# A change to a kernel

A Trainium2 kernel in Tile for eight cores. Each change is traced through the code before it is run; then its result is given, and at the end why.

## The inputs

From the reference program:

~~~python
kernel_name = 'mk_flamingo_gated_d1_seqx_r4_4456f3'
~~~

The reference program's inputs, by name, type and shape, before any split over the cores:

~~~text
x: bfloat16 [32, 112, 512]
ctx_512: bfloat16 [32, 375, 128]
g_xattn: bfloat16 [1]
g_ffn: bfloat16 [1]
L0_xattn_Wq: bfloat16 [2048, 512]
L0_xattn_w_kc_q: bfloat16 [16, 128, 384]
L0_xattn_w_kc_kv: bfloat16 [16, 128, 128]
L0_xattn_W_qr: bfloat16 [16, 384, 64]
L0_xattn_W_kr: bfloat16 [16, 128, 64]
L0_xattn_Wo: bfloat16 [512, 2048]
L0_ffn_w1: bfloat16 [2048, 512]
L0_ffn_w2: bfloat16 [512, 2048]
~~~

## The kernel

This version passes the check below.

~~~python
import contextlib
import numpy as np
import concourse.bass as bass
import concourse.tile as tile
from concourse import mybir
BF = mybir.dt.bfloat16
F32 = mybir.dt.float32
F16 = mybir.dt.float16
I16 = mybir.dt.int16
I32 = mybir.dt.int32
AF = mybir.ActivationFunctionType
ALU = mybir.AluOpType
AX = mybir.AxisListType
ALL = [list(range(8))]
C8 = ("core_a", "core_b", "hbm")
B, S, L, D, DC, H, CQ, R = 4, 112, 375, 512, 128, 16, 384, 64
T = B * S
HID = 2048
MAGIC = 1536.0
LAG = 4
SUM_LO, SUM_HI = 1e-25, 1e25
def input_shard_spec():
    return {
        "x": (C8, None, None),
        "ctx_512": (C8, None, None),
        "L0_xattn_w_kc_kv": (C8, None, None),
        "L0_xattn_W_qr": (C8, None, None),
        "L0_xattn_W_kr": (C8, None, None),
        "L0_xattn_Wo": (None, C8),
        "L0_ffn_w1": (C8, None),
        "L0_ffn_w2": (C8, None),
    }
def _tables():
    import ml_dtypes
    def rope(length, dim):
        inv = (1.0 / 10000.0 ** (np.arange(0, dim, 2, dtype=np.float32) / np.float32(dim))).astype(np.float32)
        f = np.arange(length, dtype=np.float32)[:, None] * inv[None, :]
        return np.repeat(np.sin(f), 2, -1), np.repeat(np.cos(f), 2, -1)
    sq, cq = rope(S, CQ)
    chunks = [np.arange(0, 128), np.r_[128:192, 320:384], np.arange(192, 320)]
    idx = np.arange(CQ)
    part = (idx + 192) % CQ
    sgn = np.where(idx < 192, 1.0, -1.0)
    sp = sq[:, part] * sgn[None, :]
    cos = np.stack([cq[:, c].T for c in chunks], 1)
    sin = np.stack([sp[:, c].T for c in chunks], 1)
    qt = np.stack([cos, sin], 1).astype(ml_dtypes.bfloat16)
    sk, ck = rope(L, DC)
    sks = sk * np.where(np.arange(DC) < 64, -1.0, 1.0)[None, :]
    kt = np.stack([ck.reshape(125, 3, DC), sks.reshape(125, 3, DC)], 1).astype(ml_dtypes.bfloat16)
    return qt, kt, np.eye(128).astype(ml_dtypes.bfloat16)
def kernel(tc, ins, outs):
    nc = tc.nc
    out = outs[0]
    qt_np, kt_np, id_np = _tables()
    qt_d = nc.inline_tensor(qt_np.reshape(128, -1), name="qrope_tab")
    kt_d = nc.inline_tensor(kt_np.reshape(125, -1), name="krope_tab")
    id_d = nc.inline_tensor(id_np, name="ident_tab")
    PS = bass.MemoryType.PSUM
    V, A, G, PE = nc.vector, nc.scalar, nc.gpsimd, nc.tensor
    with contextlib.ExitStack() as es:
        const = es.enter_context(tc.tile_pool(name="const", bufs=1))
        pA = es.enter_context(tc.tile_pool(name="psA", bufs=4, space=PS))
        pB = es.enter_context(tc.tile_pool(name="psB", bufs=2, space=PS))
        pC = es.enter_context(tc.tile_pool(name="psC", bufs=2, space=PS))
        def psA(shape, dt=F32):
            return pA.tile(shape, dt, name="pa_t", tag="a")
        def psB(shape, dt=F32):
            return pB.tile(shape, dt, name="pb_t", tag="b")
        def psC(shape, dt=F32):
            return pC.tile(shape, dt, name="pc_t", tag="c")
        pa_cm = tc.tile_pool(name="pa", bufs=1)
        pa = pa_cm.__enter__()
        pw_cm = tc.tile_pool(name="pwq", bufs=1)
        pwq = pw_cm.__enter__()
        wqr = pa.tile([128, 2, 3, R], BF, name="wqr")
        for hh in range(2):
            A.dma_start(out=wqr[:, hh, :, :], in_=ins["L0_xattn_W_qr"][hh].rearrange("(c p) r -> p c r", p=128))
        wkr = pa.tile([128, 2, R], BF, name="wkr")
        A.dma_start(out=wkr[:], in_=ins["L0_xattn_W_kr"].rearrange("h d r -> d h r"))
        ident = const.tile([128, 128], BF, name="ident")
        nc.sync.dma_start(out=ident[:], in_=id_d[:, :])
        xt = const.tile([S, B, D], BF, name="xt")
        xv = ins["x"].rearrange("b p d -> p b d")
        nc.sync.dma_start(out=xt[:, 0:2], in_=xv[:, 0:2])
        nc.sync.dma_start(out=xt[:, 2:4], in_=xv[:, 2:4])
        wq = [pwq.tile([128, 4, D], BF, name=f"wq{i}", tag=f"s{i}") for i in range(4)]
        wqv = ins["L0_xattn_Wq"].rearrange("(h p) d -> p h d", p=128)
        wkq = [pa.tile([128, 4, CQ], BF, name=f"wkq{i}") for i in range(4)]
        wkqv = ins["L0_xattn_w_kc_q"].rearrange("h k q -> k h q")
        wkc = [pa.tile([128, 4, 2, 64], BF, name=f"wkc{i}") for i in range(4)]
        qtab = pa.tile([128, 2, 3, S], BF, name="qtab")
        ctx = pa.tile([125, B, 3, DC], BF, name="ctx")
        ktab = pa.tile([125, 2, 3, DC], BF, name="ktab")
        def load_w(i):
            nc.sync.dma_start(out=wq[i][:], in_=wqv[:, 4 * i:4 * i + 4, :])
            nc.sync.dma_start(out=wkq[i][:], in_=wkqv[:, 4 * i:4 * i + 4, :])
        load_w(0)
        nc.sync.dma_start(out=qtab[:].rearrange("p a b c -> p (a b c)"), in_=qt_d[:, :])
        load_w(1)
        load_w(2)
        load_w(3)
        nc.sync.dma_start(out=ctx[:], in_=ins["ctx_512"].rearrange("b (p c) d -> p b c d", p=125))
        nc.sync.dma_start(out=ktab[:].rearrange("p a b c -> p (a b c)"), in_=kt_d[:, :])
        wo = pwq.tile([128, 4, 256], BF, name="wo", tag="s2")
        nc.sync.dma_start(out=wo[:], in_=ins["L0_xattn_Wo"].rearrange("(c p) k -> p c k", p=128))
        wkv = pa.tile([128, 2, DC], BF, name="wkv")
        nc.sync.dma_start(out=wkv[:], in_=ins["L0_xattn_w_kc_kv"].rearrange("h k d -> k h d"))
        w1 = pwq.tile([128, 2, D], BF, name="w1", tag="s1")
        nc.sync.dma_start(out=w1[:], in_=ins["L0_ffn_w1"].rearrange("(c p) d -> p c d", p=128))
        w2 = pwq.tile([64, HID], BF, name="w2", tag="s0")
        nc.sync.dma_start(out=w2[:], in_=ins["L0_ffn_w2"][:, :])
        gx = const.tile([128, 2], BF, name="gx")
        nc.sync.dma_start(out=gx[:, 0:1], in_=ins["g_xattn"][:].partition_broadcast(128))
        nc.sync.dma_start(out=gx[:, 1:2], in_=ins["g_ffn"][:].partition_broadcast(128))
        mhalf = const.tile([128, 4], F32, name="mhalf")
        G.memset(mhalf[:], -0.5)
        ones = const.tile([128, 128], F32, name="ones")
        G.memset(ones[:], 1.0)
        def gather(dst, src):
            with tc.collective(replica_groups=ALL, shared_outs=[dst], sems=1) as cc:
                (recv,) = cc.sems
                inc = cc.remote_dma_broadcast_einops(dst, src, remote_sem=recv, repeat="R p f -> S p R f")
                cc.wait_inc(recv, inc, acquire=[dst])
        wqrT = pa.tile([64, 2, CQ], BF, name="wqrT")
        pq = psB([64, 2, CQ], BF)
        for hh in range(2):
            for c in range(3):
                PE.transpose(pq[:, hh, c * 128:(c + 1) * 128], wqr[:, hh, c, :], ident[:])
        A.copy(wqrT[:], pq[:])
        wkrT = pa.tile([64, 2, DC], BF, name="wkrT")
        pk = psB([64, 2, DC], BF)
        for hh in range(2):
            PE.transpose(pk[:, hh, :], wkr[:, hh, :], ident[:])
        A.copy(wkrT[:], pk[:])
        m_mine = pa.tile([128, 2, 3, DC], BF, name="m_mine")
        for hh in range(2):
            pm = psB([128, 3, DC])
            rhs = wkrT[:, hh, :]
            PE.matmul(pm[:, 0, :], wqrT[:, hh, 0:128], rhs, start=True, stop=True)
            PE.matmul(pm[:, 2, :], wqrT[:, hh, 192:320], rhs, start=True, stop=True)
            for half in range(2):
                o = half * 64
                PE.matmul(pm[o:o + 64, 1, :], wqrT[:, hh, 128 + half * 192:192 + half * 192], rhs, start=True, stop=True)
            A.copy(m_mine[:, hh, :, :], pm[:])
        m_all = pa.tile([128, 8, 2 * 3 * DC], BF, name="m_all")
        gather(m_all[:], m_mine[:].rearrange("p a b c -> p (a b c)"))
        m4 = m_all[:].rearrange("p r (a b c) -> p r a b c", a=2, b=3)
        mc = pa.tile([128, 8, 2, DC], BF, name="mc")
        st1 = pa.tile([S, B, 6], F32, name="st1")
        mv1 = pa.tile([S, B, 2], F32, name="mv1")
        rs1 = pa.tile([S, B], F32, name="rs1")
        xnT = pa.tile([128, 4, T], BF, name="xnT")
        for b in range(B):
            V.bn_stats(st1[:, b, :], xt[:, b, :])
            V.bn_aggr(mv1[:, b, :], st1[:, b, :])
            if b % 2 == 1:
                V.tensor_scalar(rs1[:, b - 1:b + 1], mv1[:, b - 1:b + 1, 1], 1e-5, None, ALU.add)
                G.tensor_tensor(rs1[:, b - 1:b + 1], rs1[:, b - 1:b + 1], mhalf[:S, 0:2], ALU.pow)
        for b in range(B):
            xn = pa.tile([S, D], BF, name="xn", bufs=2)
            V.tensor_scalar(xn[:], xt[:, b, :], mv1[:, b, 0:1], rs1[:, b:b + 1], ALU.subtract, ALU.mult)
            pt = psC([128, 4, S], BF)
            for c in range(4):
                PE.transpose(pt[:, c, :], xn[:, c * 128:(c + 1) * 128], ident[:S, :S])
            (V.tensor_copy if b % 2 else A.copy)(xnT[:, :, b * S:(b + 1) * S], pt[:])
        wqT = pa.tile([128, 4, H, 128], BF, name="wqT")
        def wq_transpose(i):
            pw = psC([128, 4, 2, 128], BF)
            for hh in range(2):
                h = 2 * i + hh
                for c in range(4):
                    PE.transpose(pw[:, c, hh, :], wq[h // 4][:, h % 4, c * 128:(c + 1) * 128], ident[:])
            (A.copy if i % 2 == 0 else V.tensor_copy)(wqT[:, :, 2 * i:2 * i + 2, :], pw[:])
        def wkc_copy(i):
            G.tensor_copy(wkc[i][:], wkq[i][:].rearrange("p h (a b) -> p h a b", a=2)[:, :, :, 128:192])
        kvr = const.tile([125, B, 3, 130], BF, name="kvr")
        kvT = const.tile([128, B, 3, 125], BF, name="kvT")
        G.memset(kvr[:, :, :, 128:130], 1.0)
        kw = {}
        def kv_rope(b):
            t1 = pa.tile([125, 3, DC], BF, name="t1")
            t2 = pa.tile([125, 3, DC], BF, name="t2")
            V.tensor_tensor(t1[:], ctx[:, b], ktab[:, 0], ALU.mult)
            V.tensor_tensor(t2[:, :, 0:64], ctx[:, b, :, 64:128], ktab[:, 1, :, 0:64], ALU.mult)
            V.tensor_tensor(t2[:, :, 64:128], ctx[:, b, :, 0:64], ktab[:, 1, :, 64:128], ALU.mult)
            V.tensor_tensor(kvr[:, b, :, 0:128], t1[:], t2[:], ALU.add)
            pt = psC([128, 3, 126], BF)
            for c in range(3):
                PE.transpose(pt[:, c, 0:125], kvr[:, b, c, 0:128], ident[:125, :125])
            A.copy(kvT[:, b], pt[:, :, 0:125])
        v_all = const.tile([128, 8, 2 * D], BF, name="v_all")
        f_all = const.tile([128, 8, 2048], BF, name="f_all")
        def prep_v():
            woT = pa.tile([128, 2, D], BF, name="woT")
            pw = psC([128, 2, D], BF)
            for hh in range(2):
                for c in range(4):
                    PE.transpose(pw[:, hh, c * 128:(c + 1) * 128], wo[:, c, hh * 128:(hh + 1) * 128], ident[:])
            A.copy(woT[:], pw[:])
            v_mine = pa.tile([128, 2, D], BF, name="v_mine")
            for hh in range(2):
                pv = psC([128, D])
                PE.matmul(pv[:], wkv[:, hh, :], woT[:, hh, :], start=True, stop=True)
                A.copy(v_mine[:, hh, :], pv[:])
            gather(v_all[:], v_mine[:].rearrange("p a b -> p (a b)"))
        def wquant(src, dst, p, n):
            sc = pa.tile([128, 2], F32, name="wsc")
            V.tensor_reduce(sc[:p, 0:1], src, AX.X, ALU.add, apply_absolute_value=True)
            V.tensor_scalar(sc[:p, 0:1], sc[:p, 0:1], 1.0 / n, 1e-5, ALU.mult, ALU.max)
            V.reciprocal(sc[:p, 1:2], sc[:p, 0:1])
            q16 = pwq.tile([128, HID], F16, name="wq16", tag="s3")
            V.tensor_scalar(q16[:p, :n], src, sc[:p, 1:2], MAGIC, ALU.mult, ALU.add)
            V.tensor_scalar(q16[:p, :n], q16[:p, :n], MAGIC, 1.0, ALU.subtract, ALU.min)
            V.tensor_scalar(dst, q16[:p, :n], -1.0, sc[:p, 0:1], ALU.max, ALU.mult)
        def prep_f():
            f_mine = pwq.tile([128, 2048], BF, name="f_mine", tag="s2")
            w1q = pa.tile([128, 2, D], BF, name="w1q")
            for c in range(2):
                wquant(w1[:, c, :], w1q[:, c, :], 128, D)
            pw = psC([128, 4, 256], BF)
            for c in range(2):
                for d in range(4):
                    PE.transpose(pw[:, d, c * 128:(c + 1) * 128], w1q[:, c, d * 128:(d + 1) * 128], ident[:])
            A.copy(f_mine[:, 0:1024], pw[:].rearrange("p a b -> p (a b)"))
            w2q = pa.tile([64, HID], BF, name="w2q")
            wquant(w2[:], w2q[:], 64, HID)
            pw = psC([128, 16, 64], BF)
            for c in range(16):
                PE.transpose(pw[:, c, :], w2q[:, c * 128:(c + 1) * 128], ident[:64, :64])
            A.copy(f_mine[:, 1024:2048], pw[:].rearrange("p a b -> p (a b)"))
            gather(f_all[:], f_mine[:])
        qkT = const.tile([128, H, T], BF, name="qkT")
        for i in range(4):
            wkc_copy(i)
        for i in range(8):
            if i < 2:
                wq_transpose(i)
        for half in range(2):
            o = 64 * half
            G.tensor_copy(mc[o:o + 64], m4[64 - o:128 - o, :, :, 1, :])
        rp_cm = tc.tile_pool(name="rp", bufs=3)
        rp = rp_cm.__enter__()
        qb_t, pc_t, ps_t, qh_t = {}, {}, {}, {}
        def st_q(h):
            p = psB([128, T])
            for c in range(4):
                PE.matmul(p[:], wqT[:, c, h, :], xnT[:, c, :], start=c == 0, stop=c == 3)
            qh = qh_t[h] = rp.tile([128, T], BF, name="qh")
            A.copy(qh[:], p[:])
        def st_qb(h):
            qh = qh_t.pop(h)
            w, wc = wkq[h // 4], wkc[h // 4]
            qb = rp.tile([128, 3, B, S], BF, name="qb")
            for c, lhs in enumerate((w[:, h % 4, 0:128], wc[:, h % 4].rearrange("p a b -> p (a b)"), w[:, h % 4, 192:320])):
                p = psA([128, T])
                PE.matmul(p[:], lhs, qh[:], start=True, stop=True)
                A.copy(qb[:, c].rearrange("p b s -> p (b s)"), p[:])
            pc = pc_t[h] = rp.tile([128, 3, B, S], BF, name="pc", bufs=LAG + 2)
            ps = ps_t[h] = rp.tile([128, 3, B, S], BF, name="ps", bufs=LAG + 2)
            V.tensor_tensor(pc[:], qb[:], qtab[:, 0].unsqueeze(2).to_broadcast([128, 3, B, S]), ALU.mult)
            V.tensor_tensor(ps[:], qb[:], qtab[:, 1].unsqueeze(2).to_broadcast([128, 3, B, S]), ALU.mult)
            V.tensor_tensor(pc[:, 0], pc[:, 0], ps[:, 2], ALU.add)
            V.tensor_tensor(pc[:, 2], pc[:, 2], ps[:, 0], ALU.add)
        def st_qk(h):
            pc, ps = pc_t.pop(h), ps_t.pop(h)
            p = psC([128, T])
            f2 = lambda ap: ap.rearrange("p b s -> p (b s)")
            ops = [(m4[:, h // 2, h % 2, 0, :], pc[:, 0]), (m4[:, h // 2, h % 2, 1, :], pc[:, 1]),
                   (mc[:, h // 2, h % 2, :], ps[:, 1]), (m4[:, h // 2, h % 2, 2, :], pc[:, 2])]
            for i, (w, r) in enumerate(ops):
                PE.matmul(p[:], w, f2(r), start=i == 0, stop=i == 3)
            A.copy(qkT[:, h, :], p[:])
        tg = const.tile([128, 2], F32, name="tg")
        for i in range(H + LAG + 1):
            if i < H:
                st_q(i)
            if 0 <= i - 1 < H:
                st_qb(i - 1)
            if i % 2 == 0 and 2 + i // 2 < 8:
                wq_transpose(2 + i // 2)
            if 0 <= i - 1 - LAG:
                st_qk(i - 1 - LAG)
            if 6 <= i < 10:
                kv_rope(i - 6)
            if i == 10:
                prep_v()
            if i == 12:
                A.activation(tg[:], gx[:], AF.Tanh)
                prep_f()
        rp_cm.__exit__(None, None, None)
        pw_cm.__exit__(None, None, None)
        pa_cm.__exit__(None, None, None)
        pc_ = es.enter_context(tc.tile_pool(name="pcl", bufs=1, reuse_waits="tile"))
        wk = es.enter_context(tc.tile_pool(name="wk", bufs=2, reuse_waits="tile"))
        ctxT = pc_.tile([128, H, T], BF, name="ctxT")
        x2 = pc_.tile([S, B, D], F32, name="x2")
        rec = pc_.tile([S, B, H], F32, name="rec")
        st2 = pc_.tile([S, B, 6], F32, name="st2")
        mv2 = pc_.tile([S, B, 2], F32, name="mv2")
        am = pc_.tile([S, B, 4], F32, name="am")
        xqT = pc_.tile([128, 4, T], BF, name="xqT")
        ex_t, cn_t = {}, {}
        def at_scores(u):
            b, g = divmod(u, 4)
            ex = ex_t[u] = wk.tile([125, 3, 448], BF, name="ex", bufs=3)
            for c in range(3):
                p = psA([128, 448])
                PE.matmul(p[:125], kvT[:, b, c, :], qkT[:, 4 * g:4 * g + 4, b * S:(b + 1) * S], start=True, stop=True)
                A.activation(ex[:, c, :], p[:125], AF.Exp)
        def at_ctx(u):
            b, g = divmod(u, 4)
            ex = ex_t.pop(u)
            cn = cn_t[u] = wk.tile([S, 4, DC], BF, name="cn", bufs=3)
            for j in range(2):
                p = psB([S, 2, 130])
                for hh in range(2):
                    for c in range(3):
                        o = (2 * j + hh) * S
                        PE.matmul(p[:, hh, 0:129], ex[:, c, o:o + S], kvr[:, b, c, 0:129], start=c == 0, stop=c == 2)
                h0 = 4 * g + 2 * j
                r = rec[:, b, h0:h0 + 2].unsqueeze(2)
                V.reciprocal(r, p[:, :, 128:129])
                V.tensor_tensor(cn[:, 2 * j:2 * j + 2, :], p[:, :, 0:128], r.to_broadcast([S, 2, DC]), ALU.mult)
        def at_tr(u):
            b, g = divmod(u, 4)
            cn = cn_t.pop(u)
            pt = psC([128, 4, S], BF)
            for hh in range(4):
                PE.transpose(pt[:, hh, :], cn[:, hh, :], ident[:S, :S])
            V.tensor_copy(ctxT[:, 4 * g:4 * g + 4, b * S:(b + 1) * S], pt[:])
        def outproj(b):
            po = psC([S, D])
            for h in range(H):
                PE.matmul(po[:], ctxT[:, h, b * S:(b + 1) * S], v_all[:, h // 2, (h % 2) * D:(h % 2 + 1) * D], start=h == 0, stop=h == H - 1)
            V.scalar_tensor_tensor(x2[:, b, :], po[:], tg[:S, 0:1], xt[:, b, :], ALU.mult, ALU.add)
        def ln2(b):
            V.bn_stats(st2[:, b, :], x2[:, b, :])
            V.bn_aggr(mv2[:, b, :], st2[:, b, :])
            V.tensor_scalar(am[:, b, 2:3], mv2[:, b, 1:2], 1e-5, None, ALU.add)
            G.tensor_tensor(am[:, b, 2:3], am[:, b, 2:3], mhalf[:S, 0:1], ALU.pow)
            xc = wk.tile([S, D], F32, name="xc")
            V.tensor_scalar(xc[:], x2[:, b, :], mv2[:, b, 0:1], am[:, b, 2:3], ALU.subtract, ALU.mult)
            V.tensor_reduce(am[:, b, 0:1], xc[:], AX.X, ALU.max, apply_absolute_value=True)
            V.tensor_scalar(am[:, b, 0:1], am[:, b, 0:1], 1e-5, 1.0 / 127.0, ALU.max, ALU.mult)
            V.reciprocal(am[:, b, 1:2], am[:, b, 0:1])
            x16 = wk.tile([S, D], F16, name="x16")
            V.tensor_scalar(x16[:], xc[:], am[:, b, 1:2], MAGIC, ALU.mult, ALU.add)
            xq = wk.tile([S, D], BF, name="xq")
            V.tensor_scalar(xq[:], x16[:], MAGIC, am[:, b, 0:1], ALU.subtract, ALU.mult)
            pt = psB([128, 4, S], BF)
            for c in range(4):
                PE.transpose(pt[:, c, :], xq[:, c * 128:(c + 1) * 128], ident[:S, :S])
            A.copy(xqT[:, :, b * S:(b + 1) * S], pt[:])
        NU = 16
        at_scores(0)
        for u in range(NU + 2):
            if u + 1 < NU:
                at_scores(u + 1)
            if u < NU:
                at_ctx(u)
            if 1 <= u and u - 1 < NU:
                at_tr(u - 1)
            if u >= 5 and (u - 5) % 4 == 0:
                outproj((u - 5) // 4)
                if u < NU + 1:
                    ln2((u - 5) // 4)
            if u == NU - 1:
                dmy = wk.tile([128, 1], F32, name="dmy")
                A.activation(dmy[:], ones[:, 0:1], AF.Gelu_apprx_tanh)
        fl = pc_.tile([S, 4], F32, name="fl")
        rv = rec[:].rearrange("p b h -> p (b h)")
        V.tensor_reduce(fl[:, 0:1], rv, AX.X, ALU.max)
        V.tensor_reduce(fl[:, 1:2], rv, AX.X, ALU.min)
        V.tensor_scalar(fl[:, 2:3], fl[:, 0:1], 1.0 / SUM_LO, None, ALU.is_gt)
        V.tensor_scalar(fl[:, 3:4], fl[:, 1:2], 1.0 / SUM_HI, None, ALU.is_lt)
        pf = psB([128, 2])
        PE.matmul(pf[0:1, :], ones[:S, 0:1], fl[:, 2:4], start=True, stop=True)
        bad_f = pc_.tile([1, 2], F32, name="bad_f")
        bad = pc_.tile([1, 1], I32, name="bad")
        V.tensor_copy(bad_f[:], pf[0:1, :])
        V.tensor_tensor(bad[:], bad_f[:, 0:1], bad_f[:, 1:2], ALU.add)
        engines = (mybir.EngineType.PE, mybir.EngineType.DVE, mybir.EngineType.Activation, mybir.EngineType.Pool, mybir.EngineType.SP)
        badv = nc.values_load(bad[0:1, 0:1], engines, min_val=0, max_val=2 * S)
        with tc.If(badv > 0):
            with tc.For_i(0, H) as h:
                for b in range(B):
                    ps_ = psA([128, 3, 125])
                    PE.matmul(ps_[:S], qkT[:, bass.ds(h, 1), b * S:(b + 1) * S].rearrange("p a s -> p (a s)"), kvT[:, b], start=True, stop=True)
                    mx_ = wk.tile([S, 4], F32, name="mx_")
                    V.tensor_reduce(mx_[:, 0:1], ps_[:S].rearrange("p a b -> p (a b)"), AX.X, ALU.max, negate=True)
                    pp = wk.tile([S, 3, 126], BF, name="pp")
                    A.activation(pp[:, :, 0:125], ps_[:S], AF.Exp, bias=mx_[:, 0:1], accum_out=mx_[:, 1:2])
                    V.reciprocal(mx_[:, 2:3], mx_[:, 1:2])
                    V.tensor_scalar(pp[:, :, 0:125], pp[:, :, 0:125], mx_[:, 2:3], None, ALU.mult)
                    pt = psB([128, 3, S], BF)
                    for c in range(3):
                        PE.transpose(pt[:125, c, :], pp[:, c, 0:125], ident[:S, :S])
                    ppT = wk.tile([125, 3, S], BF, name="ppT")
                    V.tensor_copy(ppT[:], pt[:125])
                    px = psB([128, S])
                    for c in range(3):
                        PE.matmul(px[:], kvr[:, b, c, 0:128], ppT[:, c, :], start=c == 0, stop=c == 2)
                    V.tensor_copy(ctxT[:, bass.ds(h, 1), b * S:(b + 1) * S].rearrange("p a s -> p (a s)"), px[:])
            for b in range(B):
                outproj(b)
                if b < B - 1:
                    ln2(b)
        ln2(B - 1)
        gT = pc_.tile([128, 2, 16, 2 * S], BF, name="gT")
        hq = pc_.tile([128, 16, 2 * S], I16, name="hq")
        hqb = pc_.tile([128, 2, 16, 2 * S], BF, name="hqb")
        hs = pc_.tile([S, B, 3], F32, name="hs")
        y = pc_.tile([S, B, D], BF, name="y")
        yall = [pc_.tile([S, 8, D], BF, name=f"yall{b}") for b in range(B)]
        N2 = 2 * S
        def ffn1(hf):
            mxa = wk.tile([128, 2, N2], BF, name="mxa")
            mna = wk.tile([128, 2, N2], BF, name="mna")
            for cp in range(8):
                p = psA([128, 2, N2])
                w1v = f_all[:, cp, 0:1024].rearrange("p (d n) -> p d n", d=4)
                for k in range(2):
                    for d in range(4):
                        PE.matmul(p[:, k, :], w1v[:, d, k * 128:(k + 1) * 128], xqT[:, d, hf * N2:(hf + 1) * N2], start=d == 0, stop=d == 3)
                g = gT[:, hf, 2 * cp:2 * cp + 2, :]
                A.activation(g, p[:], AF.Gelu_apprx_tanh)
                if cp == 0:
                    prev = g
                else:
                    V.tensor_tensor(mxa[:], g, prev if cp == 1 else mxa[:], ALU.max)
                    V.tensor_tensor(mna[:], g, prev if cp == 1 else mna[:], ALU.min)
            return mxa, mna
        def hquant(hf, mm):
            mxa, mna = mm
            V.scalar_tensor_tensor(mxa[:], mna[:], -1.0, mxa[:], ALU.mult, ALU.max)
            V.tensor_tensor(mxa[:, 0, :], mxa[:, 0, :], mxa[:, 1, :], ALU.max)
            pmx = psB([S, 2, 128], BF)
            for j in range(2):
                PE.transpose(pmx[:, j, :], mxa[:, 0, j * S:(j + 1) * S], ident[:])
            hv = hs[:, 2 * hf:2 * hf + 2]
            V.tensor_reduce(hv[:, :, 0:1], pmx[:], AX.X, ALU.max)
            V.tensor_scalar(hv[:, :, 1:2], hv[:, :, 0:1], 1e-5, 1.0 / 127.0, ALU.max, ALU.mult)
            V.reciprocal(hv[:, :, 2:3], hv[:, :, 1:2])
            V.tensor_scalar(hv[:, :, 1:2], hv[:, :, 1:2], tg[:S, 1:2], None, ALU.mult)
            pbc = psB([128, N2])
            for j in range(2):
                dg = wk.tile([S, S], F32, name="dg")
                V.tensor_scalar(dg[:], ident[:S, :S], hs[:, 2 * hf + j, 2:3], None, ALU.mult)
                PE.matmul(pbc[:, j * S:(j + 1) * S], ones[:S, :], dg[:], start=True, stop=True)
            for q in range(4):
                V.tensor_tensor(hq[:, 4 * q:4 * q + 4], gT[:, hf, 4 * q:4 * q + 4], pbc[:].unsqueeze(1).to_broadcast([128, 4, N2]), ALU.mult)
                V.tensor_copy(hqb[:, hf, 4 * q:4 * q + 4], hq[:, 4 * q:4 * q + 4])
        def ffn2(b):
            py = psC([S, 8, 64])
            hf, o = b // 2, (b % 2) * S
            for c in range(16):
                PE.matmul(py[:], hqb[:, hf, c, o:o + S], f_all[:, :, 1024 + c * 64:1024 + (c + 1) * 64], start=c == 0, stop=c == 15)
            V.scalar_tensor_tensor(y[:, b, :], py[:].rearrange("p a b -> p (a b)"), hs[:, b, 1:2], x2[:, b, :], ALU.mult, ALU.add)
            gather(yall[b][:], y[:, b, :])
            ov = out.rearrange("(r b) p d -> b p r d", b=B)[b]
            nc.sync.dma_start(out=ov[:, 0:4], in_=yall[b][:, 0:4])
            A.dma_start(out=ov[:, 4:8], in_=yall[b][:, 4:8])
        mA = ffn1(0)
        mB = ffn1(1)
        hquant(0, mA)
        ffn2(0)
        ffn2(1)
        hquant(1, mB)
        ffn2(2)
        ffn2(3)
~~~

## The check

Each version is built for the chip and then run in the instruction-level simulator with its race detector on. The run must end, and the outputs must be finite and agree with the reference within bounds. A version can fail by a data race, a semaphore race, a deadlock, NaN or inf, wrong values, a read of memory that it has not written, or a refusal by the build. The simulator fills memory that was never written with NaN and refuses most reads of bytes that still belong to an earlier tile. Tile gives a tile its slot at its first write; tiles of one tag take their slots in the order in which the code first writes them, while other ready work may be reordered; a deadlock over slots is found when the kernel is built.

## Change 1, to the kernel above

~~~diff
--- before.py
+++ after.py
@@ -106,10 +106,6 @@
         nc.sync.dma_start(out=wo[:], in_=ins["L0_xattn_Wo"].rearrange("(c p) k -> p c k", p=128))
         wkv = pa.tile([128, 2, DC], BF, name="wkv")
         nc.sync.dma_start(out=wkv[:], in_=ins["L0_xattn_w_kc_kv"].rearrange("h k d -> k h d"))
-        w1 = pwq.tile([128, 2, D], BF, name="w1", tag="s1")
-        nc.sync.dma_start(out=w1[:], in_=ins["L0_ffn_w1"].rearrange("(c p) d -> p c d", p=128))
-        w2 = pwq.tile([64, HID], BF, name="w2", tag="s0")
-        nc.sync.dma_start(out=w2[:], in_=ins["L0_ffn_w2"][:, :])
         gx = const.tile([128, 2], BF, name="gx")
         nc.sync.dma_start(out=gx[:, 0:1], in_=ins["g_xattn"][:].partition_broadcast(128))
         nc.sync.dma_start(out=gx[:, 1:2], in_=ins["g_ffn"][:].partition_broadcast(128))
@@ -190,7 +186,8 @@
                 PE.transpose(pt[:, c, 0:125], kvr[:, b, c, 0:128], ident[:125, :125])
             A.copy(kvT[:, b], pt[:, :, 0:125])
         v_all = const.tile([128, 8, 2 * D], BF, name="v_all")
-        f_all = const.tile([128, 8, 2048], BF, name="f_all")
+        f1_all = const.tile([128, 8, 1024], BF, name="f1_all")
+        f2_all = const.tile([128, 8, 1024], BF, name="f2_all")
         def prep_v():
             woT = pa.tile([128, 2, D], BF, name="woT")
             pw = psC([128, 2, D], BF)
@@ -204,32 +201,6 @@
                 PE.matmul(pv[:], wkv[:, hh, :], woT[:, hh, :], start=True, stop=True)
                 A.copy(v_mine[:, hh, :], pv[:])
             gather(v_all[:], v_mine[:].rearrange("p a b -> p (a b)"))
-        def wquant(src, dst, p, n):
-            sc = pa.tile([128, 2], F32, name="wsc")
-            V.tensor_reduce(sc[:p, 0:1], src, AX.X, ALU.add, apply_absolute_value=True)
-            V.tensor_scalar(sc[:p, 0:1], sc[:p, 0:1], 1.0 / n, 1e-5, ALU.mult, ALU.max)
-            V.reciprocal(sc[:p, 1:2], sc[:p, 0:1])
-            q16 = pwq.tile([128, HID], F16, name="wq16", tag="s3")
-            V.tensor_scalar(q16[:p, :n], src, sc[:p, 1:2], MAGIC, ALU.mult, ALU.add)
-            V.tensor_scalar(q16[:p, :n], q16[:p, :n], MAGIC, 1.0, ALU.subtract, ALU.min)
-            V.tensor_scalar(dst, q16[:p, :n], -1.0, sc[:p, 0:1], ALU.max, ALU.mult)
-        def prep_f():
-            f_mine = pwq.tile([128, 2048], BF, name="f_mine", tag="s2")
-            w1q = pa.tile([128, 2, D], BF, name="w1q")
-            for c in range(2):
-                wquant(w1[:, c, :], w1q[:, c, :], 128, D)
-            pw = psC([128, 4, 256], BF)
-            for c in range(2):
-                for d in range(4):
-                    PE.transpose(pw[:, d, c * 128:(c + 1) * 128], w1q[:, c, d * 128:(d + 1) * 128], ident[:])
-            A.copy(f_mine[:, 0:1024], pw[:].rearrange("p a b -> p (a b)"))
-            w2q = pa.tile([64, HID], BF, name="w2q")
-            wquant(w2[:], w2q[:], 64, HID)
-            pw = psC([128, 16, 64], BF)
-            for c in range(16):
-                PE.transpose(pw[:, c, :], w2q[:, c * 128:(c + 1) * 128], ident[:64, :64])
-            A.copy(f_mine[:, 1024:2048], pw[:].rearrange("p a b -> p (a b)"))
-            gather(f_all[:], f_mine[:])
         qkT = const.tile([128, H, T], BF, name="qkT")
         for i in range(4):
             wkc_copy(i)
@@ -287,7 +258,6 @@
                 prep_v()
             if i == 12:
                 A.activation(tg[:], gx[:], AF.Tanh)
-                prep_f()
         rp_cm.__exit__(None, None, None)
         pw_cm.__exit__(None, None, None)
         pa_cm.__exit__(None, None, None)
@@ -301,6 +271,38 @@
         am = pc_.tile([S, B, 4], F32, name="am")
         xqT = pc_.tile([128, 4, T], BF, name="xqT")
         ex_t, cn_t = {}, {}
+        pf_cm = tc.tile_pool(name="pf", bufs=1, reuse_waits="tile")
+        pf = pf_cm.__enter__()
+        w1 = pf.tile([128, 2, D], BF, name="w1")
+        nc.sync.dma_start(out=w1[:], in_=ins["L0_ffn_w1"].rearrange("(c p) d -> p c d", p=128))
+        w2 = pf.tile([64, HID], BF, name="w2")
+        nc.sync.dma_start(out=w2[:], in_=ins["L0_ffn_w2"][:, :])
+        w1q = pf.tile([128, 2, D], BF, name="w1q")
+        w2q = pf.tile([64, HID], BF, name="w2q")
+        f1_mine = pf.tile([128, 1024], BF, name="f1_mine")
+        f2_mine = pf.tile([128, 1024], BF, name="f2_mine")
+        def wquant(src, dst, p, n):
+            sc = pf.tile([128, 2], F32, name="wsc", bufs=2)
+            q16 = pf.tile([128, HID], F16, name="wq16")
+            A.activation(q16[:p, :n], src, AF.Abs, accum_out=sc[:p, 0:1])
+            V.tensor_scalar(sc[:p, 0:1], sc[:p, 0:1], 1.0 / n, 1e-5, ALU.mult, ALU.max)
+            V.reciprocal(sc[:p, 1:2], sc[:p, 0:1])
+            V.tensor_scalar(q16[:p, :n], src, sc[:p, 1:2], MAGIC, ALU.mult, ALU.add)
+            V.tensor_scalar(q16[:p, :n], q16[:p, :n], MAGIC, 1.0, ALU.subtract, ALU.min)
+            V.tensor_scalar(dst, q16[:p, :n], -1.0, sc[:p, 0:1], ALU.max, ALU.mult)
+        def prep_f1():
+            pw = psB([128, 4, 256], BF)
+            for c in range(2):
+                for d in range(4):
+                    PE.transpose(pw[:, d, c * 128:(c + 1) * 128], w1q[:, c, d * 128:(d + 1) * 128], ident[:])
+            A.copy(f1_mine[:], pw[:].rearrange("p a b -> p (a b)"))
+            gather(f1_all[:], f1_mine[:])
+        def prep_f2():
+            pw = psB([128, 16, 64], BF)
+            for c in range(16):
+                PE.transpose(pw[:, c, :], w2q[:, c * 128:(c + 1) * 128], ident[:64, :64])
+            A.copy(f2_mine[:], pw[:].rearrange("p a b -> p (a b)"))
+            gather(f2_all[:], f2_mine[:])
         def at_scores(u):
             b, g = divmod(u, 4)
             ex = ex_t[u] = wk.tile([125, 3, 448], BF, name="ex", bufs=3)
@@ -329,11 +331,12 @@
             for hh in range(4):
                 PE.transpose(pt[:, hh, :], cn[:, hh, :], ident[:S, :S])
             V.tensor_copy(ctxT[:, 4 * g:4 * g + 4, b * S:(b + 1) * S], pt[:])
-        def outproj(b):
-            po = psC([S, D])
-            for h in range(H):
+        def outproj(b, h0=0, h1=H):
+            po = po_t[b] = psC([S, D]) if h0 == 0 else po_t[b]
+            for h in range(h0, h1):
                 PE.matmul(po[:], ctxT[:, h, b * S:(b + 1) * S], v_all[:, h // 2, (h % 2) * D:(h % 2 + 1) * D], start=h == 0, stop=h == H - 1)
-            V.scalar_tensor_tensor(x2[:, b, :], po[:], tg[:S, 0:1], xt[:, b, :], ALU.mult, ALU.add)
+            if h1 == H:
+                V.scalar_tensor_tensor(x2[:, b, :], po_t.pop(b)[:], tg[:S, 0:1], xt[:, b, :], ALU.mult, ALU.add)
         def ln2(b):
             V.bn_stats(st2[:, b, :], x2[:, b, :])
             V.bn_aggr(mv2[:, b, :], st2[:, b, :])
@@ -346,40 +349,57 @@
             V.reciprocal(am[:, b, 1:2], am[:, b, 0:1])
             x16 = wk.tile([S, D], F16, name="x16")
             V.tensor_scalar(x16[:], xc[:], am[:, b, 1:2], MAGIC, ALU.mult, ALU.add)
-            xq = wk.tile([S, D], BF, name="xq")
+            xq = xq_t[b] = wk.tile([S, D], BF, name="xq")
             V.tensor_scalar(xq[:], x16[:], MAGIC, am[:, b, 0:1], ALU.subtract, ALU.mult)
+        def ln2_tr(b):
+            xq = xq_t.pop(b)
             pt = psB([128, 4, S], BF)
             for c in range(4):
                 PE.transpose(pt[:, c, :], xq[:, c * 128:(c + 1) * 128], ident[:S, :S])
             A.copy(xqT[:, :, b * S:(b + 1) * S], pt[:])
+        po_t, xq_t = {}, {}
         NU = 16
+        fl = pc_.tile([S, 4], F32, name="fl")
+        bad_f = pc_.tile([1, 2], F32, name="bad_f")
+        bad = pc_.tile([1, 1], I32, name="bad")
+        ms = tc.manual_schedule(engines={mybir.EngineType.PE})
+        ms.__enter__()
         at_scores(0)
-        for u in range(NU + 2):
+        for u in range(NU):
             if u + 1 < NU:
                 at_scores(u + 1)
-            if u < NU:
-                at_ctx(u)
-            if 1 <= u and u - 1 < NU:
-                at_tr(u - 1)
-            if u >= 5 and (u - 5) % 4 == 0:
-                outproj((u - 5) // 4)
-                if u < NU + 1:
-                    ln2((u - 5) // 4)
-            if u == NU - 1:
+            else:
                 dmy = wk.tile([128, 1], F32, name="dmy")
                 A.activation(dmy[:], ones[:, 0:1], AF.Gelu_apprx_tanh)
-        fl = pc_.tile([S, 4], F32, name="fl")
+            at_ctx(u)
+            if u >= 1:
+                at_tr(u - 1)
+            if u in (1, 2):
+                wquant(w1[:, u - 1, :], w1q[:, u - 1, :], 128, D)
+            if u == 4:
+                prep_f1()
+                wquant(w2[:], w2q[:], 64, HID)
+            if u == 8:
+                prep_f2()
+            if u >= 5 and u % 4 == 1:
+                outproj(u // 4 - 1)
+                ln2(u // 4 - 1)
+            if u >= 7 and u % 4 == 3:
+                ln2_tr(u // 4 - 1)
+        pf_cm.__exit__(None, None, None)
         rv = rec[:].rearrange("p b h -> p (b h)")
         V.tensor_reduce(fl[:, 0:1], rv, AX.X, ALU.max)
         V.tensor_reduce(fl[:, 1:2], rv, AX.X, ALU.min)
         V.tensor_scalar(fl[:, 2:3], fl[:, 0:1], 1.0 / SUM_LO, None, ALU.is_gt)
         V.tensor_scalar(fl[:, 3:4], fl[:, 1:2], 1.0 / SUM_HI, None, ALU.is_lt)
-        pf = psB([128, 2])
-        PE.matmul(pf[0:1, :], ones[:S, 0:1], fl[:, 2:4], start=True, stop=True)
-        bad_f = pc_.tile([1, 2], F32, name="bad_f")
-        bad = pc_.tile([1, 1], I32, name="bad")
-        V.tensor_copy(bad_f[:], pf[0:1, :])
+        outproj(3, 0, 12)
+        at_tr(15)
+        pf_ = psB([128, 2])
+        PE.matmul(pf_[0:1, :], ones[:S, 0:1], fl[:, 2:4], start=True, stop=True)
+        V.tensor_copy(bad_f[:], pf_[0:1, :])
         V.tensor_tensor(bad[:], bad_f[:, 0:1], bad_f[:, 1:2], ALU.add)
+        outproj(3, 12, 16)
+        ms.__exit__(None, None, None)
         engines = (mybir.EngineType.PE, mybir.EngineType.DVE, mybir.EngineType.Activation, mybir.EngineType.Pool, mybir.EngineType.SP)
         badv = nc.values_load(bad[0:1, 0:1], engines, min_val=0, max_val=2 * S)
         with tc.If(badv > 0):
@@ -406,35 +426,38 @@
                 outproj(b)
                 if b < B - 1:
                     ln2(b)
+                    ln2_tr(b)
         ln2(B - 1)
-        gT = pc_.tile([128, 2, 16, 2 * S], BF, name="gT")
-        hq = pc_.tile([128, 16, 2 * S], I16, name="hq")
-        hqb = pc_.tile([128, 2, 16, 2 * S], BF, name="hqb")
-        hs = pc_.tile([S, B, 3], F32, name="hs")
-        y = pc_.tile([S, B, D], BF, name="y")
-        yall = [pc_.tile([S, 8, D], BF, name=f"yall{b}") for b in range(B)]
+        ff = es.enter_context(tc.tile_pool(name="ff", bufs=1, reuse_waits="tile"))
+        gT = ff.tile([128, 2, 16, 2 * S], BF, name="gT")
+        hqb = ff.tile([128, 2, 16, 2 * S], BF, name="hqb")
+        hs = ff.tile([S, B, 3], F32, name="hs")
+        y = ff.tile([S, B, D], BF, name="y")
+        yall = [ff.tile([S, 8, D], BF, name=f"yall{b}") for b in range(B)]
         N2 = 2 * S
-        def ffn1(hf):
-            mxa = wk.tile([128, 2, N2], BF, name="mxa")
-            mna = wk.tile([128, 2, N2], BF, name="mna")
-            for cp in range(8):
+        mm_t, py_t = {}, {}
+        def ffn1(hf, c0, c1):
+            if c0 == 0:
+                mm_t[hf] = [wk.tile([128, 2, N2], BF, name="mxa"), wk.tile([128, 2, N2], BF, name="mna")]
+            mxa, mna = mm_t[hf]
+            for cp in range(c0, c1):
                 p = psA([128, 2, N2])
-                w1v = f_all[:, cp, 0:1024].rearrange("p (d n) -> p d n", d=4)
+                w1v = f1_all[:, cp, :].rearrange("p (d n) -> p d n", d=4)
                 for k in range(2):
                     for d in range(4):
                         PE.matmul(p[:, k, :], w1v[:, d, k * 128:(k + 1) * 128], xqT[:, d, hf * N2:(hf + 1) * N2], start=d == 0, stop=d == 3)
                 g = gT[:, hf, 2 * cp:2 * cp + 2, :]
                 A.activation(g, p[:], AF.Gelu_apprx_tanh)
-                if cp == 0:
-                    prev = g
-                else:
+                if cp > 0:
+                    prev = gT[:, hf, 0:2, :]
                     V.tensor_tensor(mxa[:], g, prev if cp == 1 else mxa[:], ALU.max)
-                    V.tensor_tensor(mna[:], g, prev if cp == 1 else mna[:], ALU.min)
-            return mxa, mna
-        def hquant(hf, mm):
-            mxa, mna = mm
+                    G.tensor_tensor(mna[:], g, prev if cp == 1 else mna[:], ALU.min)
+        def hq_max(hf):
+            mxa, mna = mm_t[hf]
             V.scalar_tensor_tensor(mxa[:], mna[:], -1.0, mxa[:], ALU.mult, ALU.max)
             V.tensor_tensor(mxa[:, 0, :], mxa[:, 0, :], mxa[:, 1, :], ALU.max)
+        def hq_scale(hf):
+            mxa = mm_t.pop(hf)[0]
             pmx = psB([S, 2, 128], BF)
             for j in range(2):
                 PE.transpose(pmx[:, j, :], mxa[:, 0, j * S:(j + 1) * S], ident[:])
@@ -442,30 +465,47 @@
             V.tensor_reduce(hv[:, :, 0:1], pmx[:], AX.X, ALU.max)
             V.tensor_scalar(hv[:, :, 1:2], hv[:, :, 0:1], 1e-5, 1.0 / 127.0, ALU.max, ALU.mult)
             V.reciprocal(hv[:, :, 2:3], hv[:, :, 1:2])
-            V.tensor_scalar(hv[:, :, 1:2], hv[:, :, 1:2], tg[:S, 1:2], None, ALU.mult)
-            pbc = psB([128, N2])
+            dg_t[hf] = []
             for j in range(2):
                 dg = wk.tile([S, S], F32, name="dg")
                 V.tensor_scalar(dg[:], ident[:S, :S], hs[:, 2 * hf + j, 2:3], None, ALU.mult)
-                PE.matmul(pbc[:, j * S:(j + 1) * S], ones[:S, :], dg[:], start=True, stop=True)
+                dg_t[hf].append(dg)
+            V.tensor_scalar(hv[:, :, 1:2], hv[:, :, 1:2], tg[:S, 1:2], None, ALU.mult)
+        def hq_quant(hf):
+            pbc = psB([128, N2])
+            for j in range(2):
+                PE.matmul(pbc[:, j * S:(j + 1) * S], ones[:S, :], dg_t[hf][j][:], start=True, stop=True)
             for q in range(4):
-                V.tensor_tensor(hq[:, 4 * q:4 * q + 4], gT[:, hf, 4 * q:4 * q + 4], pbc[:].unsqueeze(1).to_broadcast([128, 4, N2]), ALU.mult)
-                V.tensor_copy(hqb[:, hf, 4 * q:4 * q + 4], hq[:, 4 * q:4 * q + 4])
-        def ffn2(b):
-            py = psC([S, 8, 64])
+                hq = wk.tile([128, 4, N2], I16, name="hq", bufs=3)
+                V.tensor_tensor(hq[:], gT[:, hf, 4 * q:4 * q + 4], pbc[:].unsqueeze(1).to_broadcast([128, 4, N2]), ALU.mult)
+                A.copy(hqb[:, hf, 4 * q:4 * q + 4], hq[:])
+        def ffn2(b, c0=0, c1=16):
+            py = py_t[b] = psC([S, 8, 64]) if c0 == 0 else py_t[b]
             hf, o = b // 2, (b % 2) * S
-            for c in range(16):
-                PE.matmul(py[:], hqb[:, hf, c, o:o + S], f_all[:, :, 1024 + c * 64:1024 + (c + 1) * 64], start=c == 0, stop=c == 15)
+            for c in range(c0, c1):
+                PE.matmul(py[:], hqb[:, hf, c, o:o + S], f2_all[:, :, c * 64:(c + 1) * 64], start=c == 0, stop=c == 15)
+            if c1 < 16:
+                return
             V.scalar_tensor_tensor(y[:, b, :], py[:].rearrange("p a b -> p (a b)"), hs[:, b, 1:2], x2[:, b, :], ALU.mult, ALU.add)
             gather(yall[b][:], y[:, b, :])
             ov = out.rearrange("(r b) p d -> b p r d", b=B)[b]
             nc.sync.dma_start(out=ov[:, 0:4], in_=yall[b][:, 0:4])
             A.dma_start(out=ov[:, 4:8], in_=yall[b][:, 4:8])
-        mA = ffn1(0)
-        mB = ffn1(1)
-        hquant(0, mA)
-        ffn2(0)
-        ffn2(1)
-        hquant(1, mB)
-        ffn2(2)
-        ffn2(3)
+        dg_t = {}
+        with tc.manual_schedule(engines={mybir.EngineType.PE}):
+            ffn1(0, 0, 6)
+            ln2_tr(3)
+            ffn1(0, 6, 8)
+            hq_max(0)
+            ffn1(1, 0, 2)
+            hq_scale(0)
+            ffn1(1, 2, 4)
+            hq_quant(0)
+            ffn1(1, 4, 8)
+            hq_max(1)
+            ffn2(0, 0, 8)
+            hq_scale(1)
+            ffn2(0, 8, 16)
+            hq_quant(1)
+            for b in range(1, B):
+                ffn2(b)
~~~

### Trace

1. The hunks in order:
 - Loads: `w1` (tag `s1`) and `w2` (tag `s0`) leave `pwq`.
 - `f_all` splits into `f1_all` and `f2_all`, [128, 8, 1024] each.
 - The old `wquant` and `prep_f` go, with tags `s2` (`f_mine`) and `s3` (`wq16`), as does the call at `i == 12`.
 - A new pool `pf` holds `w1`, `w2`, `w1q`, `w2q`, `f1_mine`, `f2_mine`, `wsc` (2) and `wq16`. `wquant` sums on ScalarE. `prep_f1` and `prep_f2` use PSUM tag b.
 - `outproj` takes a head range; `ln2` splits off `ln2_tr`.
 - The attention loop runs 16 trips under `manual_schedule` for PE, with a new tail.
 - The fallback gains `ln2_tr(b)`.
 - FFN tiles move to pool `ff`. `ffn1`, `hquant` and `ffn2` are cut in pieces; `hq` becomes a 3-slot `wk` tile; the minimum moves to GpSimd and the int16 cast to ScalarE.

2. Weight loads. Does anything still read the old tiles? `w1` and `w2` were read only by `prep_f`, which is gone; `wo` keeps tag `s2` after `wq[2]`. The new loads write `pf` after `pa`, `pwq` and `rp` exit, so they may land on those pools' bytes. The pool carries `reuse_waits="tile"`, as `pcl` and `wk` do, and Tile makes the first write depend on the release. The loads sit last among the input loads on the SP queue, so no earlier load is held behind them.

3. Quantisation. `A.activation(q16[:p, :n], src, AF.Abs, accum_out=sc[:p, 0:1])` writes the sum to fp32 `sc` and the absolute values to `q16`. The Trainium skill on ScalarE lists abs among the filler functions of every set and has an accumulator that adds fp32 results along the free dimension, so the sum equals the old reduce up to rounding. Then V overwrites `q16`, a write after write on a tracked tile. The three calls cover `w1[:, 0]` at u=1, `w1[:, 1]` at u=2 and `w2` with p=64, n=2048 at u=4. One `wq16` slot serves all three, since each call's last V line frees it and no call waits on a later one. `w1q` is complete before `prep_f1` at u=4, `w2q` before `prep_f2` at u=8.

4. Gathers. `f1_mine` has 4·256 = 1024 columns, and `f1_all[:, cp, :].rearrange("p (d n) -> p d n", d=4)` reads that layout. `f2_mine` has 16·64 = 1024, and `f2_all[:, :, c * 64:(c + 1) * 64]` drops the 1024 offset correctly. Both transpose tiles are 2048 B, one bank. Could a peer write before the bytes are free? `f1_all` and `f2_all` are in `const`, bytes no other tile held. `yall` lies in `ff` on recycled bytes; before, it lay in `pcl`, recycled too, and each gather names `shared_outs=[dst]`. How the ready signal is built is not printed, but its form is unchanged.

5. Attention loop by trips. u=0: `at_scores(0)`, `at_scores(1)`, `at_ctx(0)`. u=1: scores 2, ctx 1, tr 0. At u=5, `u // 4 - 1` = 0: `outproj(0)` needs units 0..3, and `at_tr(3)` ran at u=4. `ln2_tr(0)` comes at u=7. u=9 and 11 serve b=1; u=13 and 15 serve b=2. At u=15 the `else` issues the dummy gelu, then ctx 15 and tr 14. `ex` has at most two units live of 3 slots, and `cn` two of 3.

6. Can the fixed PE order deadlock? In `at_scores` three of tag a's 4 slots are taken, each freed by an Exp that waits on its own matmuls and on an `ex` slot, which earlier PE work frees. Tag b gets two tiles from `at_ctx`, then perhaps one more, freed by V or A copies that need no later PE work. `prep_f1` waits for V's `w1q`, which needs DMA and ScalarE Abs alone. No cycle arises.

7. Tail. `outproj(3, 0, 12)` reads heads 0..11, written by `at_tr` of 12, 13 and 14. It opens an accumulation in one tag c bank; `at_tr(15)` takes the other. Does a transpose or the `pf_` matmul clear the open group's bits? The PSUM page confines a clear to the output's bank and quadrants; tags c and b give other banks. `outproj(3, 12, 16)` has start False and stop at h=15, then `po_t.pop(3)` feeds `x2`. `fl` reads `rec`, complete after `at_ctx(15)`. The new names `pf_`, `po_t`, `xq_t` are bound before the first call, and `pf` is no longer rebound.

8. Fallback. `outproj(b)` defaults to all heads and makes a fresh bank; `ln2_tr(b)` follows `ln2(b)` for b<3. After the If, `ln2(B - 1)` stores `xq_t[3]`, popped by `ln2_tr(3)` in the FFN block.

9. Space in bytes per partition: const about 74500; pcl 26588; wk about 32080 (ex 8064, hq 5376, xc 4096, cn 3072, the rest); ff 2·14336 + 48 + 4096 + 32768 = 65584. The sum is about 198750 against roughly 212990, so padding still leaves room. `pf`, about 20.5 KB, exits before `ff` enters, in stack order.

10. FFN. `ffn1(0, 0, 6)` reads `xqT` columns 0..223 (b 0 and 1), ready. `ln2_tr(3)` precedes `ffn1(1, 0, 2)`, which needs b=3. At cp=0 only gelu runs; at cp=1 `prev` is `gT[:, hf, 0:2, :]`; later trips use `mxa` and `mna`. Is the GpSimd minimum legal? All its operands are bf16 in SBUF, so the bar on PSUM does not apply. It shares ports with V, a cost only. Its in-place read stays on the same partitions, so each core reads its own writes. `hq_max(hf)` on V reads `mna`; Tile orders it.

11. Scale and quantise. `dg` reads column 2 of `hs` before tg multiplies column 1, so the reorder changes nothing. Four `dg` tiles share 2 slots: hf 1's are written in `hq_scale(1)`, after `hq_quant(0)`'s matmuls in PE order, so they can free. Each `hq` tile is [128, 4, 224], rounded to int16 by V and copied by ScalarE to bf16; magnitudes up to 127 are exact there. The Trainium skill does not say outright that ScalarE takes int16 input, but no printed line forbids it. The fourth `hq` waits for the first A copy, which waits only on V.

12. `ffn2(0, 0, 8)` keeps one tag c bank open while `hq_scale(1)` uses tag b. `ffn2(0, 8, 16)` reuses `py_t[0]` with start False. Chunks 0..7 need q 0 and 1, whose A copies wait on nothing later in PE order. Trips b=1..3 run whole; b=2 and 3 follow `hq_quant(1)`.

13. Weighing: no ordering, slot or index fault appeared. The riskiest new access is the split `outproj(3)` accumulation across `at_tr(15)` and `pf_`, closed by `po_t[b]` holding its own tag c bank. Residual doubt lies with `manual_schedule` and the int16 ScalarE copy. The forecast is a pass.

Verdict before the run: it passes the check (chance of passing: 80 in 100).

### Result

The version was refused by the build.

~~~text
AssertionError: tensor_tensor on nc.gpsimd: min with in0 dt.bfloat16, in1 dt.bfloat16 and out dt.bfloat16 has no Pool-engine datapath: with a floating-point out the Pool engine runs only pow, or add, subtract and mult on floating-point inputs (neuron-cc: NCC_IBIR766 "the Pool engine only supports pow/add/subtract/mult for float TensorTensor", or NCC_IXCG966 / NCC_IXCG083 when in0 is a 32- or 64-bit integer); use nc.vector.tensor_tensor
~~~

## Trying a fix

The message refuses a GpSimd `tensor_tensor` with `min` whose two inputs and output are all bfloat16: with a floating-point output the Pool engine runs only pow, add, subtract and mult. The one line that fits is `G.tensor_tensor(mna[:], g, prev if cp == 1 else mna[:], ALU.min)` in `ffn1`. There `mna` and `gT`, of which `g` and `prev` are views, are BF. The change moved this minimum from `V` to `G`. Step 10 of the trace looked at memory space, ports and partitions, not at whether the engine has the operation. The repair has to take the same minimum on an engine that has it, and the message names `nc.vector.tensor_tensor`. The other GpSimd `tensor_tensor` calls, on `rs1` and `am`, use pow, which the message allows.

~~~diff
--- before.py
+++ after.py
@@ -452,5 +452,5 @@
                     prev = gT[:, hf, 0:2, :]
                     V.tensor_tensor(mxa[:], g, prev if cp == 1 else mxa[:], ALU.max)
-                    G.tensor_tensor(mna[:], g, prev if cp == 1 else mna[:], ALU.min)
+                    V.tensor_tensor(mna[:], g, prev if cp == 1 else mna[:], ALU.min)
         def hq_max(hf):
             mxa, mna = mm_t[hf]
~~~

The minimum returns to the engine that ran it in the passing kernel, with the same operands, so this refusal ends. No tile, slot or byte is added, and VectorE needs no later PE work for it, so no new wait cycle appears. What the refusal may have hidden is the rest of the change: the fixed PE order, the int16 ScalarE copy, the Abs accumulation and the `pf` pool on recycled bytes. The trace found none of these at fault, so a pass is likelier. Chance of passing: 80 in 100.

The patched version passed the check.

The build accepts the patched version and the check passes, so the message's rule was the whole refusal and it hid no second fault that this check finds. The patch cures the fault for the check; the version was not run on a chip. It gives up one part of the change: the minimum runs on VectorE again, not on GpSimd. No hunk was tested alone.

## Why change 1 failed

The deciding rule comes from the build's message: what Pool's `tensor_tensor` may run depends on the operation together with the dtypes, not only on where the operands live. Before the change the minimum was a `V.tensor_tensor`, which protected it. In the failing version cp=0 skips the call through `if cp > 0`, so the build first meets it at cp=1 of `ffn1(0, 0, 6)`, with `prev` as in1.

On a chip. The build refuses this version, so no program exists and nothing reaches a chip.

The trace in hindsight. Step 10 went wrong. It asked "Is the GpSimd minimum legal?" and answered "All its operands are bf16 in SBUF, so the bar on PSUM does not apply." Memory space and partition ownership were checked; the operation itself was not.

The printed diff shows a `V` to `G` swap on an `ALU.min` with a bf16 output, while every `G.tensor_tensor` in the passing kernel uses `ALU.pow`. That contrast was a reason to question the operation, though not a proof of the rule.

Step 13 named the split `outproj(3)`, `manual_schedule` and the int16 ScalarE copy as the doubts and left this line out. The patched version keeps all three and passes.

To carry over. When a `tensor_tensor` moves from `nc.vector` to `nc.gpsimd`, check its ALU operation together with its dtypes, not only where its operands live: with a floating-point output this builder allows Pool only pow, or add, subtract and mult on floating-point inputs, so a bf16 min is refused.
